# A change to a kernel

A Trainium2 kernel in raw Bass. Each change is traced through the code before it is run; then its result is given, and at the end why.

## The inputs

From the reference program:

~~~python
kernel_name = 'mk_adj_preln_d1_adj_r2_c4dc38'
_drawn_inputs = setup_inputs
def setup_inputs(seed: int=0):
    np.random.seed(seed)
    _w = jnp.asarray
    def _rec_inputs():
        import jax
        import jax.numpy as jnp
        _gk = jax.random.key(seed)
        x = 7.22e-05 + 1 * jax.random.normal(jax.random.fold_in(_gk, 1), (64, 128, 128), jnp.float32)
        _w = (1.0 + jnp.arange(128, dtype=jnp.float32)) ** (-0.5)
        _w = _w / _w.mean()
        _pij = jnp.clip(0.0625 * _w[:, None] * _w[None, :], 0.0, 1.0)
        _a = jax.random.uniform(jax.random.fold_in(_gk, 2), (64, 128, 128)) < _pij
        _af = _a.astype(jnp.float32)
        adj = _af
        _nm = jnp.ones((64, 128), dtype=bool)
        nodemask = jnp.where(_nm, 1.0, 0.0).astype(jnp.float32)
        return (x, adj, nodemask)
    x, adj, nodemask = _rec_inputs()
    def _L0_gnn_setup():
        import jax, jax.numpy as jnp
        import numpy as np
        B, N, D, C, L = (64, 256, 128, 128, 5)
        EDGE_P = 0.02
        def _gru_cell(m, h, w_ih, w_hh, b_ih, b_hh):
            gi = m @ w_ih.T + b_ih
            gh = h @ w_hh.T + b_hh
            i_r, i_z, i_n = jnp.split(gi, 3, axis=-1)
            h_r, h_z, h_n = jnp.split(gh, 3, axis=-1)
            r = jax.nn.sigmoid(i_r + h_r)
            z = jax.nn.sigmoid(i_z + h_z)
            n = jnp.tanh(i_n + r * h_n)
            return (1.0 - z) * n + z * h
        key = jax.random.key(seed)
        ks = jax.random.split(key, 8)
        x = jax.random.normal(ks[0], (B, N, D), dtype=jnp.float32)
        adj = (jax.random.uniform(ks[1], (B, N, N)) < EDGE_P).astype(jnp.float32)
        mask = jnp.ones((B, N), dtype=jnp.float32)
        s = 1.0 / np.sqrt(C).astype(np.float32)
        weight = jax.random.uniform(ks[2], (L, C, C), minval=-s, maxval=s, dtype=jnp.float32)
        w_ih = jax.random.uniform(ks[3], (3 * C, C), minval=-s, maxval=s, dtype=jnp.float32)
        w_hh = jax.random.uniform(ks[4], (3 * C, C), minval=-s, maxval=s, dtype=jnp.float32)
        b_ih = jax.random.uniform(ks[5], (3 * C,), minval=-s, maxval=s, dtype=jnp.float32)
        b_hh = jax.random.uniform(ks[6], (3 * C,), minval=-s, maxval=s, dtype=jnp.float32)
        return dict(x=x, adj=adj, mask=mask, weight=weight, w_ih=w_ih, w_hh=w_hh, b_ih=b_ih, b_hh=b_hh)
    _L0_gnn_all = _L0_gnn_setup()
    _L0_gnn_in = {k: v for k, v in _L0_gnn_all.items() if k in ('weight', 'w_ih', 'w_hh', 'b_ih', 'b_hh')}
    del _L0_gnn_all
    return {'x': x, 'adj': adj, 'nodemask': nodemask, 'L0_gnn_weight': _L0_gnn_in['weight'], 'L0_gnn_w_ih': _L0_gnn_in['w_ih'], 'L0_gnn_w_hh': _L0_gnn_in['w_hh'], 'L0_gnn_b_ih': _L0_gnn_in['b_ih'], 'L0_gnn_b_hh': _L0_gnn_in['b_hh']}
def setup_inputs(seed=0):
    import zlib
    import numpy as np
    out = dict(_drawn_inputs(seed))
    spreads = {}
    factors = {}
    for name, (base, spread) in spreads.items():
        noise = np.random.default_rng([zlib.crc32(name.encode()), seed]).standard_normal(out[name].shape)
        drawn = base * np.exp(spread * noise) if base else spread * noise
        out[name] = jnp.asarray(drawn.astype(out[name].dtype))
    for name, factor in factors.items():
        out[name] = (out[name] * factor).astype(out[name].dtype)
    return out
~~~

## The kernel

This version passes the check below.

~~~python
from contextlib import ExitStack
import concourse.bass as bass
from concourse import mybir
ALU = mybir.AluOpType
ACT = mybir.ActivationFunctionType
AX = mybir.AxisListType
F32 = mybir.dt.float32
F16 = mybir.dt.float16
I32 = mybir.dt.int32
P = 128
TG = 4
TILE = TG * P
GATES = 3
CG = GATES * P
EPS = 1e-05
ENTER = (3, 1, 1, 1, 1, 1, 1, 1, 1, 1, 4)
RING = 10
ADJ = 4
LN = 3
XSEM = 8
LEAD = 9
GAP = 4
STEPS = dict(moments=0, aggregate=1, inverse=1, shift=2, adjacency=2, ln0=3, ln1=4, high=5, turn=5, low=5, state=6, hp=6)
FOLDS = (-1, 1, 4, 9, 14)
EXPONENT = 0x7F800000
TOP = 2.0 ** 14
def gnn_kernel(nc, x, adj, maskT, fold_lhs, w_ihT, w_hhT, bias_ih, bias_hh, ident, out):
    B = x.shape[0]
    L = fold_lhs.shape[1]
    TILES = B // TG
    LAST = L - 1
    round_of = [g for g, count in enumerate(ENTER) for _ in range(count)]
    units = [(t, g - round_of[t]) for g in range(len(ENTER) + LAST) for t in range(TILES) if 0 <= g - round_of[t] < L]
    N = len(units)
    at = {u: K for K, u in enumerate(units)}
    inner = [sum(l < LAST for _, l in units[:K + 1]) for K in range(N)]
    plan = {
        0: dict.fromkeys(STEPS, -1),
        1: dict(STEPS, moments=-1, aggregate=-1, inverse=-1, shift=-1, adjacency=-1, ln0=-1, ln1=-1, high=-1, low=-1,
                turn=0, hp=0, state=0),
        2: dict(STEPS, moments=-1, aggregate=-1, inverse=-1, shift=-1, adjacency=0, ln0=0, ln1=0, high=0, low=0,
                turn=1, hp=0, state=1),
        3: dict(STEPS, moments=0, aggregate=0, inverse=0, shift=1, adjacency=1, ln0=1, ln1=2, high=2, low=2,
                turn=3, hp=3, state=3),
    }
    begin = N
    for t in reversed(range(len(plan), TILES)):
        begin = min(at[t, 0] - LEAD, begin - GAP)
        plan[t] = {step: begin + later for step, later in STEPS.items()}
    def due(step, K):
        return [t for t in range(TILES) if plan[t][step] == K]
    ends = {}
    for t in range(TILES):
        ends[t] = min(at[t, LAST] + 2, N - 1) if t < TILES - 1 else N
    ending = {K: [t for t in ends if ends[t] == K] for K in range(N + 1)}
    folding = {FOLDS[l]: l for l in range(1, L)}
    x_t = x.rearrange("(t g) n d -> t n g d", g=TG)
    adj_t = adj.rearrange("(t g) i j -> t i g j", g=TG)
    out_t = out.rearrange("(t g) n d -> t n g d", g=TG)
    with ExitStack() as ctx:
        def sb(name, shape, dt=F32):
            return ctx.enter_context(nc.sbuf_tensor(name, shape, dt))
        def bank(name):
            return ctx.enter_context(nc.psum_tensor(name, [P, TILE], F32))
        def sem(name):
            return ctx.enter_context(nc.semaphore(name))
        x_all = sb("x_all", [P, TILES, TILE])
        adj_in = sb("adj_in", [P, ADJ, TILE])
        mask_sb = sb("mask_sb", [P, B])
        ident_sb = sb("ident_sb", [P, P])
        ones = sb("ones", [P, P])
        blank = sb("blank", [P, TILE], F16)
        fold_in = sb("fold_in", [P, L * P])
        wih_sb = sb("wih_sb", [P, CG])
        whh_sb = sb("whh_sb", [P, CG])
        table_warm = sb("table_warm", [P, 1])
        u_hi = sb("u_hi", [P, CG], F16)
        u_lo = sb("u_lo", [P, CG], F16)
        v_hi = sb("v_hi", [P, L, CG], F16)
        v_lo = sb("v_lo", [P, L, CG], F16)
        b_ih = sb("b_ih", [P, GATES])
        b_hh = sb("b_hh", [P, GATES])
        b_sum = sb("b_sum", [P, GATES])
        b_hn = sb("b_hn", [P, 1])
        w_max = sb("w_max", [P, 3])
        w_bound = sb("w_bound", [P, 2])
        top = sb("top", [P, 1])
        power = sb("power", [P, 1], I32)
        unscale = sb("unscale", [P, 1])
        scale = sb("scale", [P, 1])
        bn = sb("bn", [P, 2, TG, 6])
        mean_var = sb("mean_var", [P, 2, TG, 2])
        var_eps = sb("var_eps", [P, 2, TG])
        eps = sb("eps", [P, TG])
        neg_half = sb("neg_half", [P, TG])
        rstd = sb("rstd", [P, 2, TG])
        shift = sb("shift", [P, 2, TG])
        h0 = sb("h0", [P, LN, TILE])
        a = sb("a", [P, RING, TILE], F16)
        h = sb("h", [P, RING, TILE])
        hp = ctx.enter_context(nc.sbuf_tensor("hp", [P, RING, 2 * TG, P], F16))
        nat = ctx.enter_context(nc.sbuf_tensor("nat", [P, RING, 2 * TG, P], F16))
        s_hi = sb("s_hi", [P, 2, TILE], F16)
        s_lo = sb("s_lo", [P, 2, TILE], F16)
        r = sb("r", [P, TILE])
        z = sb("z", [P, 2, TILE])
        rhn = sb("rhn", [P, TILE])
        zh = sb("zh", [P, 2, TILE])
        ps_r, ps_z, ps_hn = bank("ps_r"), bank("ps_z"), bank("ps_hn")
        ps_in = (bank("ps_in0"), bank("ps_in1"))
        ps_s, ps_t, ps_f = bank("ps_s"), bank("ps_t"), bank("ps_f")
        x_loaded = [sem(f"x_loaded{i}") for i in range(XSEM)]
        adj_loaded = [sem(f"adj_loaded{i}") for i in range(ADJ)]
        nat_loaded = [sem(f"nat_loaded{i}") for i in range(RING)]
        hp_loaded = [sem(f"hp_loaded{i}") for i in range(RING)]
        stored = sem("stored")
        whh_loaded, wih_loaded, fold_loaded = sem("whh_loaded"), sem("wih_loaded"), sem("fold_loaded")
        bias_loaded, mask_loaded, ident_loaded = sem("bias_loaded"), sem("mask_loaded"), sem("ident_loaded")
        blank_set = sem("blank_set")
        consts_set, w_max_done, bound_mm, top_done = sem("consts_set"), sem("w_max_done"), sem("bound_mm"), sem("top_done")
        w_bound_done, power_done, unscale_done, scale_done = sem("w_bound_done"), sem("power_done"), sem("unscale_done"), sem("scale_done")
        bias_done, u_hi_done, u_lo_done = sem("bias_done"), sem("u_hi_done"), sem("u_lo_done")
        v_mm, v_hi_done, v_lo_done = sem("v_mm"), sem("v_hi_done"), sem("v_lo_done")
        bn_done, aggr_done, var_done, rstd_done = sem("bn_done"), sem("aggr_done"), sem("var_done"), sem("rstd_done")
        shift_done, h0_done, a_done, t_mm = sem("shift_done"), sem("h0_done"), sem("a_done"), sem("t_mm")
        nat_hi_init, nat_lo_init = sem("nat_hi_init"), sem("nat_lo_init")
        h_hi_init, h_lo_init, h_init = sem("h_hi_init"), sem("h_lo_init"), sem("h_init")
        s_mm, r_mm, z_mm, in_mm, f_mm = sem("s_mm"), sem("r_mm"), sem("z_mm"), sem("in_mm"), sem("f_mm")
        s_hi_done, s_lo_done = sem("s_hi_done"), sem("s_lo_done")
        r_done, z_done, n_done = sem("r_done"), sem("z_done"), sem("n_done")
        rhn_done, npre_done, zn_done, h_done = sem("rhn_done"), sem("npre_done"), sem("zn_done"), sem("h_done")
        zh_done, out_done = sem("zh_done"), sem("out_done")
        h_hi_done, h_lo_done = sem("h_hi_done"), sem("h_lo_done")
        def ps_end(t):
            return ps_t if t >= TILES - ENTER[-1] and t % 2 else ps_f
        def block_of(tile_ap, q):
            return tile_ap[:, q * P:(q + 1) * P]
        def h_hi(t):
            return hp[:, t % RING, 0:TG].rearrange("p g c -> p (g c)")
        def h_lo(t):
            return hp[:, t % RING, TG:2 * TG].rearrange("p g c -> p (g c)")
        def nat_hi(t):
            return nat[:, t % RING, 0:TG].rearrange("p g c -> p (g c)")
        def nat_lo(t):
            return nat[:, t % RING, TG:2 * TG].rearrange("p g c -> p (g c)")
        def pair(buffer, t):
            return buffer[:, t % RING].rearrange("p g c -> p (g c)")
        block = ctx.enter_context(nc.Block())
        @block.sync
        def _(sp):
            def load_x(t):
                if t >= XSEM:
                    sp.wait_ge(x_loaded[t % XSEM], 16 * (t // XSEM))
                sp.dma_start(x_all[:, t].rearrange("p (g d) -> p g d", g=TG), x_t[t]).then_inc(x_loaded[t % XSEM], 16)
            def load_adj(t):
                if t >= ADJ:
                    sp.wait_ge(a_done, t - ADJ + 1)
                sp.dma_start(adj_in[:, t % ADJ].rearrange("p (g d) -> p g d", g=TG), adj_t[t]).then_inc(
                    adj_loaded[t % ADJ], 16)
            def transpose_first(t):
                sp.wait_ge(nat_lo_init, t + 1)
                if t >= RING:
                    sp.wait_ge(r_mm, at[t - RING, LAST] + 1)
                sp.dma_start_transpose(hp[:, t % RING], pair(nat, t)).then_inc(hp_loaded[t % RING], 16)
            def transpose(K):
                t = units[K][0]
                sp.wait_ge(h_lo_done, inner[K])
                sp.dma_start_transpose(nat[:, t % RING], pair(hp, t)).then_inc(nat_loaded[t % RING], 16)
            def store(t):
                sp.wait_ge(out_done, t + 1)
                sp.dma_start(out_t[t], x_all[:, t].rearrange("p (g d) -> p g d", g=TG)).then_inc(stored, 16)
            load_x(0)
            sp.dma_start(fold_in[:].rearrange("p (l d) -> p l d", l=L), fold_lhs).then_inc(fold_loaded, 16)
            load_x(1)
            load_adj(0)
            load_x(2)
            load_adj(1)
            load_x(3)
            load_adj(2)
            load_adj(3)
            for t in range(4, XSEM):
                load_x(t)
            for K in range(N + 3):
                if 1 <= K <= N and units[K - 1][1] < LAST:
                    transpose(K - 1)
                for t in due("hp", K):
                    transpose_first(t)
                for t in due("moments", K):
                    if t >= ADJ:
                        load_adj(t)
                    if t + ADJ >= XSEM and t + ADJ < TILES:
                        load_x(t + ADJ)
                if K:
                    for t in ending.get(K - 1, ()):
                        store(t)
            sp.wait_ge(stored, 16 * TILES)
        @block.tensor
        def _(pe):
            def three(ps, w_hi, w_lo, m_hi, m_lo, start, stop):
                nc.tensor.matmul(ps[:], w_hi, m_hi, start=start, stop=False)
                nc.tensor.matmul(ps[:], w_hi, m_lo, start=False, stop=False)
                return nc.tensor.matmul(ps[:], w_lo, m_hi, start=False, stop=stop)
            def h_product(K, k, ps):
                t = units[K][0]
                three(ps, block_of(u_hi, k), block_of(u_lo, k), h_hi(t), h_lo(t), True, k == 2)
            def h_products(K):
                t, l = units[K]
                if t == 0 and l == 0:
                    pe.wait_ge(h_lo_init, 1)
                elif l == 0:
                    pe.wait_ge(hp_loaded[t % RING], 16 * (t // RING + (t % RING > 0)))
                else:
                    pe.wait_ge(h_lo_done, inner[at[t, l - 1]])
                if K:
                    pe.wait_ge(r_done, K)
                h_product(K, 0, ps_r)
                if K:
                    pe.wait_ge(z_done, K)
                h_product(K, 1, ps_z)
                if K:
                    pe.wait_ge(rhn_done, K)
                h_product(K, 2, ps_hn)
            def s_product(K, k, ps):
                t, l = units[K]
                return three(ps, block_of(v_hi[:, l], k), block_of(v_lo[:, l], k),
                             s_hi[:, K % 2], s_lo[:, K % 2], k == 2, True)
            def aggregate(K):
                t, l = units[K]
                if l == 0:
                    pe.wait_ge(nat_lo_init, t + 1)
                    pe.wait_ge(a_done, t + 1)
                else:
                    pe.wait_ge(nat_loaded[t % RING], 16 * (t // RING * LAST + l))
                if K:
                    pe.wait_ge(s_lo_done, K)
                for q in range(TG):
                    a_q = block_of(a[:, t % RING], q)
                    nc.tensor.matmul(block_of(ps_s, q), block_of(nat_hi(t), q), a_q, start=True, stop=False)
                    last = nc.tensor.matmul(block_of(ps_s, q), block_of(nat_lo(t), q), a_q, start=False, stop=True)
                last.then_inc(s_mm, 1)
            def transpose_first(t):
                pe.wait_ge(h0_done, 2 * t + 2)
                if t:
                    pe.wait_ge(h_init, t)
                for q in range(TG):
                    last = nc.tensor.transpose(block_of(ps_t, q), block_of(h0[:, t % LN], q), ident_sb[:])
                last.then_inc(t_mm, 1)
            def transpose_last(t):
                pe.wait_ge(h_done, at[t, LAST] + 1)
                if t > TILES - ENTER[-1]:
                    pe.wait_ge(out_done, t - 1)
                elif t:
                    pe.wait_ge(out_done, t)
                for q in range(TG):
                    last = nc.tensor.transpose(block_of(ps_end(t), q), block_of(h[:, t % RING], q), ident_sb[:])
                last.then_inc(f_mm, 1)
            def fold(l):
                if l:
                    pe.wait_ge(v_lo_done, l)
                nc.tensor.matmul(ps_f[:, 0:CG], block_of(fold_in, l), wih_sb[:], start=True, stop=True).then_inc(v_mm, 1)
            def awake(count):
                for _ in range(count):
                    nc.tensor.matmul(ps_in[0][:], block_of(blank, 0), blank[:], start=True, stop=True)
            def first():
                pe.wait_ge(blank_set, 1)
                awake(18)
                pe.wait_ge(consts_set, 3)
                pe.wait_ge(w_bound_done, 1)
                nc.tensor.matmul(ps_s[:, 0:2], ones[:], w_bound[:], start=True, stop=True).then_inc(bound_mm, 1)
                pe.wait_ge(ident_loaded, 16)
                transpose_first(0)
                fold(0)
                awake(8)
                pe.wait_ge(top_done, 1)
                pe.wait_ge(u_lo_done, 1)
            first()
            for K in range(N):
                h_products(K)
                if K == 0:
                    aggregate(0)
                pe.wait_ge(s_lo_done, K + 1)
                if units[K][0] == 0:
                    pe.wait_ge(v_lo_done, units[K][1] + 1)
                s_product(K, 0, ps_r).then_inc(r_mm, 1)
                s_product(K, 1, ps_z).then_inc(z_mm, 1)
                for t in due("turn", K):
                    transpose_first(t)
                if K + 1 < N:
                    for t in ending[K]:
                        transpose_last(t)
                    aggregate(K + 1)
                if K >= 2:
                    pe.wait_ge(h_done, K - 1)
                s_product(K, 2, ps_in[K % 2]).then_inc(in_mm, 1)
                if K in folding:
                    fold(folding[K])
            for K in (N - 1, N):
                for t in ending[K]:
                    transpose_last(t)
        @block.scalar
        def _(act):
            def layernorm(t, half):
                act.wait_ge(shift_done, t + 1)
                if t >= LN:
                    act.wait_ge(nat_lo_init, t - LN + 1)
                    act.wait_ge(t_mm, t - LN + 1)
                for q in (2 * half, 2 * half + 1):
                    last = nc.scalar.activation(block_of(h0[:, t % LN], q), block_of(x_all[:, t], q), ACT.Relu,
                                                bias=shift[:, t % 2, q:q + 1], scale=rstd[:, t % 2, q:q + 1])
                last.then_inc(h0_done, 1)
            def natural_high(t):
                act.wait_ge(h0_done, 2 * t + 2)
                if t >= RING:
                    act.wait_ge(s_mm, at[t - RING, LAST] + 1)
                nc.scalar.activation(nat_hi(t), h0[:, t % LN], ACT.Relu).then_inc(nat_hi_init, 1)
            def transposed_high(t):
                act.wait_ge(t_mm, t + 1)
                nc.scalar.activation(h_hi(t), ps_t[:], ACT.Relu).then_inc(h_hi_init, 1)
            def transposed(t):
                act.wait_ge(t_mm, t + 1)
                if t == 0:
                    act.wait_ge(h_lo_init, 1)
                if t >= RING:
                    act.wait_ge(f_mm, t - RING + 1)
                nc.scalar.activation(h[:, t % RING], ps_t[:], ACT.Relu).then_inc(h_init, 1)
            def s_high(K):
                act.wait_ge(s_mm, K + 1)
                nc.scalar.copy(s_hi[:, K % 2], ps_s[:]).then_inc(s_hi_done, 1)
            def gate_r(K):
                act.wait_ge(r_mm, K + 1)
                if K:
                    act.wait_ge(rhn_done, K)
                nc.scalar.activation(r[:], ps_r[:], ACT.Sigmoid, bias=b_sum[:, 0:1], scale=unscale[:, 0:1]).then_inc(r_done, 1)
            def gate_z(K):
                act.wait_ge(z_mm, K + 1)
                if K >= 2:
                    act.wait_ge(h_done, K - 1)
                nc.scalar.activation(z[:, K % 2], ps_z[:], ACT.Sigmoid, bias=b_sum[:, 1:2], scale=unscale[:, 0:1]).then_inc(z_done, 1)
            def gate_n(K):
                act.wait_ge(npre_done, K + 1)
                nc.scalar.activation(ps_in[K % 2][:], ps_in[K % 2][:], ACT.Tanh, bias=b_ih[:, 2:3],
                                     scale=unscale[:, 0:1]).then_inc(n_done, 1)
            def state_high(K):
                act.wait_ge(h_done, K + 1)
                t = units[K][0]
                nc.scalar.copy(h_hi(t), h[:, t % RING]).then_inc(h_hi_done, 1)
            def v_high(l):
                act.wait_ge(v_mm, l + 1)
                nc.scalar.activation(v_hi[:, l], ps_f[:, 0:CG], ACT.Copy, scale=scale[:, 0:1]).then_inc(v_hi_done, 1)
            def first():
                act.dma_start(whh_sb[:], w_hhT).then_inc(whh_loaded, 16)
                act.dma_start(wih_sb[:], w_ihT).then_inc(wih_loaded, 16)
                act.wait_ge(consts_set, 2)
                nc.scalar.activation(table_warm[:], eps[:, 0:1], ACT.Sigmoid)
                layernorm(0, 0)
                layernorm(0, 1)
                transposed_high(0)
                act.wait_ge(whh_loaded, 16)
                act.wait_ge(scale_done, 1)
                nc.scalar.activation(u_hi[:], whh_sb[:], ACT.Copy, scale=scale[:, 0:1]).then_inc(u_hi_done, 1)
                natural_high(0)
                v_high(0)
                layernorm(1, 0)
                s_high(0)
                layernorm(1, 1)
                natural_high(1)
                transposed(0)
                act.wait_ge(bias_done, 2)
            first()
            for K in range(N):
                gate_r(K)
                gate_z(K)
                if K + 1 < N:
                    s_high(K + 1)
                if K and units[K - 1][1] < LAST:
                    state_high(K - 1)
                gate_n(K)
                for t in due("state", K):
                    transposed(t)
                for t in due("ln0", K):
                    layernorm(t, 0)
                for t in due("ln1", K):
                    layernorm(t, 1)
                for t in due("high", K):
                    natural_high(t)
                if K in folding:
                    v_high(folding[K])
        @block.vector
        def _(dve):
            def moments(t):
                dve.wait_ge(x_loaded[t % XSEM], 16 * (t // XSEM + 1))
                if t >= 2:
                    dve.wait_ge(aggr_done, t - 1)
                for q in range(TG):
                    last = nc.vector.bn_stats(bn[:, t % 2, q], block_of(x_all[:, t], q))
                last.then_inc(bn_done, 1)
            def aggregate(t):
                dve.wait_ge(bn_done, t + 1)
                if t >= 2:
                    dve.wait_ge(var_done, t - 1)
                    dve.wait_ge(shift_done, t - 1)
                for q in range(TG):
                    last = nc.vector.bn_aggr(mean_var[:, t % 2, q], bn[:, t % 2, q])
                last.then_inc(aggr_done, 1)
            def first_adjacency(t):
                dve.wait_ge(adj_loaded[t], 16)
                nc.vector.tensor_scalar(a[:, t], adj_in[:, t], 0.0, None, ALU.not_equal).then_inc(a_done, 1)
            def shift_of(t):
                dve.wait_ge(rstd_done, t + 1)
                if t >= 2:
                    dve.wait_ge(h0_done, 2 * (t - 1))
                nc.vector.scalar_tensor_tensor(out=shift[:, t % 2], in0=mean_var[:, t % 2, :, 0], scalar=-1.0,
                                               in1=rstd[:, t % 2], op0=ALU.mult, op1=ALU.mult).then_inc(shift_done, 1)
            def transposed_low(t):
                dve.wait_ge(h_hi_init, t + 1)
                nc.vector.scalar_tensor_tensor(out=h_lo(t), in0=ps_t[:], scalar=0.0, in1=h_hi(t),
                                               op0=ALU.max, op1=ALU.subtract).then_inc(h_lo_init, 1)
            def s_low(K):
                dve.wait_ge(s_hi_done, K + 1)
                nc.vector.tensor_tensor(s_lo[:, K % 2], ps_s[:], s_hi[:, K % 2], ALU.subtract).then_inc(s_lo_done, 1)
            def r_times_hn(K):
                dve.wait_ge(r_done, K + 1)
                nc.vector.scalar_tensor_tensor(out=rhn[:], in0=ps_hn[:], scalar=b_hn[:, 0:1], in1=r[:],
                                               op0=ALU.add, op1=ALU.mult).then_inc(rhn_done, 1)
            def n_input(K):
                dve.wait_ge(in_mm, K + 1)
                dve.wait_ge(rhn_done, K + 1)
                nc.vector.tensor_tensor(ps_in[K % 2][:], ps_in[K % 2][:], rhn[:], ALU.add).then_inc(npre_done, 1)
            def new_state(K):
                t = units[K][0]
                dve.wait_ge(n_done, K + 1)
                nc.vector.scalar_tensor_tensor(out=ps_in[K % 2][:], in0=z[:, K % 2], scalar=1.0, in1=ps_in[K % 2][:],
                                               op0=ALU.subtract, op1=ALU.mult).then_inc(zn_done, 1)
                dve.wait_ge(zh_done, K + 1)
                dve.wait_ge(zn_done, K + 1)
                nc.vector.tensor_tensor(h[:, t % RING], zh[:, K % 2], ps_in[K % 2][:], ALU.subtract).then_inc(h_done, 1)
            def final(t):
                if t == 0:
                    dve.wait_ge(mask_loaded, 16)
                dve.wait_ge(f_mm, t + 1)
                for q in range(TG):
                    x_q = block_of(x_all[:, t], q)
                    last = nc.vector.scalar_tensor_tensor(
                        out=x_q, in0=block_of(ps_end(t), q), scalar=mask_sb[:, t * TG + q:t * TG + q + 1],
                        in1=x_q, op0=ALU.mult, op1=ALU.add)
                last.then_inc(out_done, 1)
            def v_low(l):
                dve.wait_ge(v_hi_done, l + 1)
                nc.vector.scalar_tensor_tensor(out=v_lo[:, l], in0=ps_f[:, 0:CG], scalar=scale[:, 0:1], in1=v_hi[:, l],
                                               op0=ALU.mult, op1=ALU.subtract).then_inc(v_lo_done, 1)
            def weight_scale():
                dve.wait_ge(whh_loaded, 16)
                nc.vector.tensor_reduce(w_bound[:, 0:1], whh_sb[:], AX.X, ALU.max, apply_absolute_value=True)
                dve.wait_ge(wih_loaded, 16)
                nc.vector.tensor_reduce(w_max[:, 0:1], wih_sb[:], AX.X, ALU.max, apply_absolute_value=True)
                dve.wait_ge(fold_loaded, 16)
                nc.vector.tensor_reduce(w_max[:, 1:2], fold_in[:], AX.X, ALU.max,
                                        apply_absolute_value=True).then_inc(w_max_done, 1)
                dve.wait_ge(w_max_done, 1)
                nc.vector.tensor_tensor(w_bound[:, 1:2], w_max[:, 0:1], w_max[:, 1:2], ALU.mult).then_inc(w_bound_done, 1)
            def scale_from_bound():
                dve.wait_ge(bound_mm, 1)
                nc.vector.tensor_reduce(top[:], ps_s[:, 0:2], AX.X, ALU.max).then_inc(top_done, 1)
                dve.wait_ge(top_done, 1)
                nc.vector.tensor_scalar(power[:], top[:].bitcast(I32), EXPONENT, None, ALU.bitwise_and).then_inc(power_done, 1)
                dve.wait_ge(power_done, 1)
                nc.vector.tensor_scalar(unscale[:], power[:].bitcast(F32), 1.0 / TOP, 2.0 ** -100, ALU.mult,
                                        ALU.max).then_inc(unscale_done, 1)
                dve.wait_ge(unscale_done, 1)
                nc.vector.reciprocal(scale[:], unscale[:]).then_inc(scale_done, 1)
            def u_low():
                dve.wait_ge(u_hi_done, 1)
                nc.vector.scalar_tensor_tensor(out=u_lo[:], in0=whh_sb[:], scalar=scale[:, 0:1], in1=u_hi[:],
                                               op0=ALU.mult, op1=ALU.subtract).then_inc(u_lo_done, 1)
            def biases():
                dve.wait_ge(bias_loaded, 32)
                nc.vector.tensor_tensor(b_sum[:], b_ih[:], b_hh[:], ALU.add).then_inc(bias_done, 1)
                nc.vector.tensor_scalar(b_hn[:], b_hh[:, 2:3], scale[:, 0:1], None, ALU.mult).then_inc(bias_done, 1)
            def first():
                nc.vector.memset(blank[:], 0.0).then_inc(blank_set, 1)
                moments(0)
                aggregate(0)
                weight_scale()
                shift_of(0)
                moments(1)
                aggregate(1)
                scale_from_bound()
                transposed_low(0)
                u_low()
                shift_of(1)
                first_adjacency(0)
                dve.wait_ge(scale_done, 1)
                biases()
                v_low(0)
                moments(2)
                aggregate(2)
                s_low(0)
                first_adjacency(1)
                shift_of(2)
                dve.wait_ge(bias_done, 2)
            first()
            for K in range(N):
                r_times_hn(K)
                n_input(K)
                if K + 1 < N:
                    s_low(K + 1)
                for t in due("moments", K):
                    moments(t)
                for t in due("aggregate", K):
                    aggregate(t)
                for t in due("shift", K):
                    shift_of(t)
                for t in due("adjacency", K):
                    if t < ADJ:
                        first_adjacency(t)
                for t in ending[K]:
                    final(t)
                new_state(K)
                if K in folding:
                    v_low(folding[K])
            for K in (N,):
                for t in ending[K]:
                    final(t)
        @block.gpsimd
        def _(pool):
            def inverse_std(t):
                pool.wait_ge(aggr_done, t + 1)
                if t >= 2:
                    pool.wait_ge(shift_done, t - 1)
                    pool.wait_ge(h0_done, 2 * (t - 1))
                nc.gpsimd.tensor_tensor(var_eps[:, t % 2], mean_var[:, t % 2, :, 1], eps[:], ALU.add).then_inc(var_done, 1)
                pool.wait_ge(var_done, t + 1)
                nc.gpsimd.tensor_tensor(rstd[:, t % 2], var_eps[:, t % 2], neg_half[:], ALU.pow).then_inc(rstd_done, 1)
            def natural_low(t):
                pool.wait_ge(nat_hi_init, t + 1)
                nc.gpsimd.tensor_tensor(nat_lo(t), h0[:, t % LN], nat_hi(t), ALU.subtract).then_inc(nat_lo_init, 1)
            def adjacency(t):
                pool.wait_ge(adj_loaded[t % ADJ], 16 * (t // ADJ + 1))
                if t >= RING:
                    pool.wait_ge(s_mm, at[t - RING, LAST] + 1)
                nc.gpsimd.tensor_scalar(a[:, t % RING], adj_in[:, t % ADJ], 0.0, 0.0, ALU.is_equal, ALU.is_equal).then_inc(a_done, 1)
            def kept(K):
                t, l = units[K]
                pool.wait_ge(z_done, K + 1)
                if l == 0:
                    pool.wait_ge(h_init, t + 1)
                if K >= 2:
                    pool.wait_ge(h_done, K - 1)
                nc.gpsimd.tensor_tensor(zh[:, K % 2], z[:, K % 2], h[:, t % RING], ALU.mult).then_inc(zh_done, 1)
            def state_low(K):
                t = units[K][0]
                pool.wait_ge(h_hi_done, inner[K])
                nc.gpsimd.tensor_tensor(h_lo(t), h[:, t % RING], h_hi(t), ALU.subtract).then_inc(h_lo_done, 1)
            def first():
                nc.gpsimd.memset(eps[:], EPS).then_inc(consts_set, 1)
                nc.gpsimd.memset(neg_half[:], -0.5).then_inc(consts_set, 1)
                nc.gpsimd.memset(ones[:], 1.0).then_inc(consts_set, 1)
                pool.dma_start(ident_sb[:], ident).then_inc(ident_loaded, 16)
                pool.dma_start(b_ih[:], bias_ih).then_inc(bias_loaded, 16)
                pool.dma_start(b_hh[:], bias_hh).then_inc(bias_loaded, 16)
                pool.dma_start(mask_sb[:], maskT).then_inc(mask_loaded, 16)
                pool.wait_ge(consts_set, 2)
                inverse_std(0)
                inverse_std(1)
                natural_low(0)
                inverse_std(2)
                natural_low(1)
            first()
            for K in range(N):
                kept(K)
                for t in due("low", K):
                    if t < ADJ:
                        natural_low(t)
                if K and units[K - 1][1] < LAST:
                    state_low(K - 1)
                for t in due("inverse", K):
                    inverse_std(t)
                for t in due("adjacency", K):
                    if t >= ADJ:
                        adjacency(t)
                for t in due("low", K):
                    if t >= ADJ:
                        natural_low(t)
def kernel(x, adj, nodemask, L0_gnn_weight, L0_gnn_w_ih, L0_gnn_w_hh, L0_gnn_b_ih, L0_gnn_b_hh):
    import numpy as np
    import concourse.bacc as bacc
    from concourse.bass_utils import run_bass_kernel_spmd
    nc = bacc.Bacc("TRN2", target_bir_lowering=False, num_devices=1)
    laid_out = {
        "x": np.asarray(x),
        "adj": np.asarray(adj),
        "maskT": np.asarray(nodemask).T,
        "fold_lhs": np.asarray(L0_gnn_weight).transpose(2, 0, 1),
        "w_ihT": np.asarray(L0_gnn_w_ih).T,
        "w_hhT": np.asarray(L0_gnn_w_hh).T,
        "bias_ih": np.asarray(L0_gnn_b_ih).reshape(GATES, P).T,
        "bias_hh": np.asarray(L0_gnn_b_hh).reshape(GATES, P).T,
        "ident": np.eye(P, dtype=np.float32),
    }
    arrays, args = {}, []
    for name, a in laid_out.items():
        a = np.ascontiguousarray(a)
        arrays[f"in_{name}"] = a
        args.append(nc.dram_tensor(f"in_{name}", a.shape, mybir.dt.from_np(a.dtype), kind="ExternalInput").ap())
    out = nc.dram_tensor("out_0", np.asarray(x).shape, F32, kind="ExternalOutput").ap()
    gnn_kernel(nc, *args, out)
    r = run_bass_kernel_spmd(nc, [arrays], core_ids=[0])
    return r.results[0]["out_0"]
~~~

## The check

Each version is built for the chip and then run in the instruction-level simulator with its race detector on. The run must end, and the outputs must be finite and agree with the reference within bounds. A version can fail by a data race, a semaphore race, a deadlock, NaN or inf, wrong values, a read of memory that it has not written, or a refusal by the build. The simulator fills memory that was never written with NaN and refuses most reads of bytes that still belong to an earlier tile.

## Change 1, to the kernel above

~~~diff
--- before.py
+++ after.py
@@ -13,7 +13,7 @@
 GATES = 3
 CG = GATES * P
 EPS = 1e-05
-ENTER = (3, 1, 1, 1, 1, 1, 1, 1, 1, 1, 4)
+ENTER = (4, 0, 1, 1, 1, 2, 1, 1, 1, 4)
 RING = 10
 ADJ = 4
 LN = 3
@@ -40,8 +40,8 @@
                 turn=0, hp=0, state=0),
         2: dict(STEPS, moments=-1, aggregate=-1, inverse=-1, shift=-1, adjacency=0, ln0=0, ln1=0, high=0, low=0,
                 turn=1, hp=0, state=1),
-        3: dict(STEPS, moments=0, aggregate=0, inverse=0, shift=1, adjacency=1, ln0=1, ln1=2, high=2, low=2,
-                turn=3, hp=3, state=3),
+        3: dict(STEPS, moments=0, aggregate=0, inverse=0, shift=0, adjacency=1, ln0=1, ln1=1, high=1, low=1,
+                turn=2, hp=1, state=2),
     }
     begin = N
     for t in reversed(range(len(plan), TILES)):
~~~

### Trace

1. Hunk 1 changes `ENTER`: it alters `round_of`, `units`, `at`, `inner`, `ends` and every `begin`, hence the reuse order of ring slots of `a`, `h`, `hp`, `nat` and the trip numbers of all steps. Hunk 2 moves tile 3's steps: shift 1→0, ln1/high/low 2→1, turn 3→2, hp 3→1, state 3→2. These touch `shift`, `h0`, `nat`, `hp`, `ps_t`, `h` and their semaphores.

2. Does `ENTER` still place 16 tiles? 4+0+1+1+1+2+1+1+1+4 = 16. Rounds: t0-3:0, t4:2, t5:3, t6:4, t7-8:5, t9:6, t10:7, t11:8, t12-15:9. The range is 10+4 = 14 rounds, so the last covers layer 4 of t12-15, and N=80. Tile 0 sits at K=0, 4, 8, 13, 19. First units: t4 12, t5 18, t6 25, t7 29, t8 30, t9 36, t10 42, t11 48, t12-15 54-57.

3. Begins, from t=15 down: 48, 44, 40, 36, 32, 28, 24, 20, 16, 12, 8, and t4 = min(12-9, 8-4) = 3. None is negative, so no step is lost. Tile 4: moments 3, inverse 4, shift/adjacency 5, ln 6-7, high/low/turn 8, state/hp 9; `aggregate(12)` is issued at K=11.

4. Trip 0 on DVE: can `shift_of(3)` hang? It waits `rstd_done`≥4 and `h0_done`≥4. Pool's K=0 order is `kept(0)`, `natural_low(2)`, `inverse_std(3)`. `natural_low(2)` needs `nat_hi_init`≥3, from ACT after `gate_n(0)`. That needs `npre_done` 1, issued by DVE before the shift. ACT also needs `t_mm`≥2, from PE's turn(1) at K=0, which asks only `h0_done`≥4 and `h_init`≥1; `layernorm(2)` has `shift_done` 3 from `first()`. `inverse_std(3)` needs `aggr_done`≥4, issued by DVE just before. Nothing needs `new_state(0)` or adjacency(2), so there is no cycle.

5. Does the early shift race on slot 1? The read of `mean_var` follows aggr_done 4 → Pool → rstd_done 4. The old `shift` readers, layernorm(1), are closed by `dve.wait_ge(h0_done, 2 * (t - 1))` = 4. The `rstd` overwrite on Pool waits `shift_done`≥2 and `h0_done`≥4.

6. Trip 1. ACT: `layernorm(3, 0)` overwrites h0 slot 0 and waits `nat_lo_init`≥1 and `t_mm`≥1, both met; `natural_high(3)` waits `h0_done`≥8. Pool runs `kept(1)`, `natural_low(3)`, then `state_low(0)`. ACT reaches high(3) without `h_lo_done`: `state_high(0)` needs `h_done` 1, `gate_n(1)` needs PE trip 1, and PE's aggregate(2) needs `nat_lo_init` 3 and `a_done` 3, both from trip 0. SP then issues transpose(0) on `h_lo_done` 1 and `transpose_first(3)` on `nat_lo_init` 4, in the order Pool supplies them.

7. Trip 2: turn(3) waits `h0_done`≥8 and `h_init`≥3, the latter after `transposed(2)` at ACT trip 1. Thus `ps_t` is free of its reader. aggregate(3) needs `nat_lo_init` 4 and `a_done` 4 (DVE adjacency(3), K=1). `transposed(3)` at K=2 gives `h_init` 4 before `kept(3)`. `h_products(3)` waits `hp_loaded[3]`≥16, which the DMA of trip 1 supplies at its full count.

8. Could the later transpose into nat slot 3 overrun the first DMA's read? transpose(3) waits `h_lo_done`≥4, reached only after h_products(3), which waited for hp_loaded[3]. All DMA transposes are issued from SP, a single stream, so the two transposing streams that the Trainium skill's DMA page warns of do not arise.

9. Folds at K=1, 4, 9, 14 supply layers 1-4; tile 0 needs them at 4, 8, 13, 19 and waits `v_lo_done`. `ps_f` is first used by `transpose_last(0)` at K=21, after v_lo_done 5 was met at 19.

10. Adjacency: Pool's first `a_done` increment is at K=5, after `kept(5)` waited `h_done`≥4, which follows DVE's adjacency(3). So increments of two engines stay ordered. load_adj(8) at K=20 needs a_done≥5, from K=5.

11. Ring reuse, t=10 on slot 0: adjacency 30 and high 33 wait `s_mm`≥20; hp 34 waits `r_mm`≥20, after all h products of unit 19 because matmuls complete in program order; state 34 waits `f_mm`≥1 (trip 21). Tile 15 on slot 5: unit 37 is the last user, end 39, and its own steps start at 48.

12. Middle, t7 and t8 sharing round 5: last units 49, 50, ends 51, 52. transpose_last(8) waits h_done≥51 and out_done≥8, from final(7) at K=51. Same-tile spacing is never under 3, and transpose(K) is fed by Pool trip K+1, before aggregate(K+3) on PE trip K+2.

13. End: t12 at 78, t13 and t14 at 79, t15 at 80. transpose_last(13) takes `ps_t` with out_done≥12; t14 waits out_done≥13; final(13), final(14) precede `new_state(79)` but need only h_done 78 and 79. t15 waits h_done 80. No cycle.

14. No fault was found. The riskiest new access is DVE's shift(3) write in trip 0 with its wait on Pool; `dve.wait_ge(rstd_done, t + 1)` and the h0_done wait close it. Shapes and arithmetic are unchanged. The forecast is a pass.

Verdict before the run: it passes the check (chance of passing: 91 in 100).

### Result

The version passed the check.

## Why change 1 passed

A near version deadlocked:

~~~text
DeadlockException: Deadlock detected!
simulate(): machine quiescent with 9 timeline(s) still parked — deadlock:
  Core 0: DVE waits for an instruction of its own.
  Core 0: DVE is stuck at I-4537 (EventSemaphore, just before kernel.py:403): bn_done (Sem154) is 4 and must be >= 5. DVE I-4621 (BNStats, kernel.py:395) would add 1, but comes 52 instructions after this wait, on the same engine; 10 more instructions would add to it.
  Core 0: PE is stuck at I-415 (EventSemaphore, just before kernel.py:238): a_done (Sem160) is 2 and must be >= 3. PL I-5821 (TensorScalarPtr, kernel.py:541) would add 1, but comes 7 instructions after I-5809, where PL is stuck; 13 more instructions would add to it.
[cut]
~~~

From that version to this one:

~~~diff
--- before.py
+++ after.py
@@ -14,5 +14,5 @@
 CG = GATES * P
 EPS = 1e-05
-ENTER = (4, 1, 1, 1, 1, 1, 1, 1, 1, 1, 3)
+ENTER = (4, 0, 1, 1, 1, 2, 1, 1, 1, 4)
 RING = 10
 ADJ = 4
~~~

The placement of tile 4 was the weak point. All of its steps are emitted only if `begin = min(at[t, 0] - LEAD, begin - GAP)` stays at 0 or above, because `due` matches trip numbers from 0 and `first()` prepares tiles 0 to 2 only. With `ENTER = (4, 0, 1, 1, 1, 2, 1, 1, 1, 4)`, `at[4, 0]` is 12 and `begin` is min(3, 4) = 3, so moments(4) runs at trip 3 and aggregate(4) at trip 4.

The near version, `(4, 1, 1, 1, 1, 1, 1, 1, 1, 1, 3)`, puts tile 4 at unit 8. Its `begin` is min(-1, 1) = -1. `moments(4)` is due at -1 and is never emitted, while aggregate(4) is due at 0 and waits for `bn_done` 5.

The message shows exactly that: `bn_done` is 4, and the next BNStats, likely moments(5) of trip 5, comes later on the same engine. DVE stops before adjacency(2) of trip 0, so `a_done` stays 2 and PE waits for 3 in aggregate(2).

Tile 3's earlier steps hold too: `dve.wait_ge(h0_done, 2 * (t - 1))` guards the old shift slot. The rule comes from the code, and the message confirms it.

On a chip. No chip run of this version is shown, and a pass in the simulator leaves that open.

The trace in hindsight. The forecast was right. Step 3 decided it: recounted, the begins run 48, 44 and so on down to 8, then 3 for tile 4, and "None is negative, so no step is lost" is the real condition. Step 14 ranks the shift of tile 3 as riskiest; the margin of tile 4 is what the near run breaks.

Step 6 is false in "in the order Pool supplies them". SP waits first for `h_lo_done` 1 and then for `nat_lo_init` 4, while Pool runs `natural_low(3)` before `state_low(0)`. The order is opposite, and harmless, since SP's second wait is met already.

Step 1 is false in that hunk 1 alters every `begin` and the trip numbers of all steps. With the old `ENTER` the begins of tiles 15 to 5 are already 48, 44 and so on down to 8; only tile 4 moves, from 2 to 3.

Step 9 is false in calling `transpose_last(0)` the first use of `ps_f`: the folds write it earlier, and `transpose_last(0)` is its first use after them.

The unit numbers, ends and ring waits of steps 2 and 7 to 13 recount correctly. The pass settles the deadlock doubts of steps 4 and 13 in the simulator only.

To carry over. When a table that places work in a software pipeline changes, compute the first trip of every step of each tile and check that none falls below the first trip of the loop unless the prologue performs it.
